# Splitting the first expert pair into two per-expert halves that flow through TensorE, ScalarE and VectorE, with a reordered second pair

A Trainium2 kernel in raw Bass, reviewed for correctness before it was run.

## The reference

~~~python
import numpy as np
import jax
import jax.numpy as jnp
def _softmax(x, axis=-1):
    return jax.nn.softmax(x, axis=axis)
def _gelu(x):
    return jax.nn.gelu(x, approximate=True)
def _silu(x):
    return jax.nn.silu(x)
def _sigmoid(x):
    return jax.nn.sigmoid(x)
def _layernorm(x, axis=-1, eps=1e-05):
    m = jnp.mean(x, axis=axis, keepdims=True)
    v = jnp.var(x, axis=axis, keepdims=True)
    return (x - m) / jnp.sqrt(v + eps)
def _scatter_add(tgt, idx, src, axis=0):
    return tgt.at[idx].add(src)
def _segment_sum(src, seg, n):
    return jax.ops.segment_sum(src, seg, n)
kernel_name = 'mk_early_fusion_d1_tok_img512_r4_da2f59'
def setup_inputs(seed: int=0):
    np.random.seed(seed)
    _w = jnp.asarray
    def _rec_inputs():
        import jax
        import jax.numpy as jnp
        _rk = jax.random.key(seed)
        x = -0.000121822 + 0.999869 * jax.random.normal(jax.random.fold_in(_rk, 1), (128, 3, 196, 196), jnp.float32)
        txt = 0.322801 + 1.18033 * jax.random.normal(jax.random.fold_in(_rk, 2), (128, 128, 128), jnp.float32)
        return (x, txt)
    x, txt = _rec_inputs()
    def _L0_tok_setup():
        import jax, jax.numpy as jnp
        import numpy as np
        B, C, H, N_P, HID = (64, 3, 196, 14, 128)
        P = H // N_P
        IN_DIM = C * P * P
        SEQ = N_P * N_P + 1
        def sinusoidal_position(length, d):
            pos = jnp.arange(length, dtype=jnp.float32)[:, None]
            i = jnp.arange(d)[None, :]
            angle = pos / jnp.power(10000.0, (2 * (i // 2)).astype(jnp.float32) / d)
            return jnp.where(i % 2 == 0, jnp.sin(angle), jnp.cos(angle)).astype(jnp.float32)
        key = jax.random.key(seed)
        k_img, k_w, k_b, k_tok = jax.random.split(key, 4)
        img = jax.random.normal(k_img, (B, C, H, H), dtype=jnp.float32)
        W = jax.random.normal(k_w, (HID, IN_DIM), dtype=jnp.float32) / np.sqrt(IN_DIM)
        b = jax.random.normal(k_b, (HID,), dtype=jnp.float32) * 0.01
        token = jax.random.uniform(k_tok, (1, HID), dtype=jnp.float32)
        pos = sinusoidal_position(SEQ, HID)
        return {'img': img, 'W': W, 'b': b, 'token': token, 'pos': pos}
    _L0_tok_all = _L0_tok_setup()
    _L0_tok_in = {k: v for k, v in _L0_tok_all.items() if k in ('W', 'b', 'token', 'pos')}
    del _L0_tok_all
    def _L0_attn_setup():
        import jax, jax.numpy as jnp
        import numpy as np
        import math
        B, L, D = (2, 512, 128)
        N_SETS, PLANES = (4, 8)
        key = jax.random.key(seed)
        ks = jax.random.split(key, 10)
        s = 1.0 / math.sqrt(D)
        return {'x': jax.random.normal(ks[0], (B, L, D), jnp.float32), 'Wk': jax.random.normal(ks[1], (D, N_SETS * PLANES), jnp.float32) * s, 'bk': jnp.zeros((N_SETS * PLANES,), jnp.float32), 'Wq': jax.random.normal(ks[2], (D, N_SETS * PLANES), jnp.float32) * s, 'bq': jnp.zeros((N_SETS * PLANES,), jnp.float32), 'Wv': jax.random.normal(ks[3], (D, D), jnp.float32) * s, 'bv': jnp.zeros((D,), jnp.float32), 'set_weights': jax.random.normal(ks[4], (N_SETS,), jnp.float32), 'pos_freqs': jax.random.uniform(ks[5], (PLANES,), jnp.float32), 'Wg': jax.random.normal(ks[6], (D, D), jnp.float32) * s, 'bg': jnp.zeros((D,), jnp.float32), 'pos_weight': jax.random.normal(ks[7], (1,), jnp.float32), 'Wo': jax.random.normal(ks[8], (D, D), jnp.float32) * s, 'bo': jnp.zeros((D,), jnp.float32)}
    _L0_attn_all = _L0_attn_setup()
    _L0_attn_in = {k: v for k, v in _L0_attn_all.items() if k in ('Wk', 'bk', 'Wq', 'bq', 'Wv', 'bv', 'set_weights', 'pos_freqs', 'Wg', 'bg', 'pos_weight', 'Wo', 'bo')}
    del _L0_attn_all
    def _L0_ffn_setup():
        import jax, jax.numpy as jnp
        import numpy as np
        E = 64
        K = 2
        D = 128
        H = 64
        NSH = 2
        ROUTE_SCALE = 2.5
        CAP = 256
        STD = 0.02
        key = jax.random.key(seed)
        ks = jax.random.split(key, 8)
        x = jax.random.normal(ks[0], (4, 512, D), dtype=jnp.float32)
        gate_w = jax.random.normal(ks[1], (E, D), dtype=jnp.float32) * STD
        w1 = jax.random.normal(ks[2], (E, D, H), dtype=jnp.float32) * STD
        w3 = jax.random.normal(ks[3], (E, D, H), dtype=jnp.float32) * STD
        w2 = jax.random.normal(ks[4], (E, H, D), dtype=jnp.float32) * STD
        sw1 = jax.random.normal(ks[5], (D, H * NSH), dtype=jnp.float32) * STD
        sw3 = jax.random.normal(ks[6], (D, H * NSH), dtype=jnp.float32) * STD
        sw2 = jax.random.normal(ks[7], (H * NSH, D), dtype=jnp.float32) * STD
        return {'x': x, 'gate_w': gate_w, 'w1': w1, 'w3': w3, 'w2': w2, 'sw1': sw1, 'sw3': sw3, 'sw2': sw2}
    _L0_ffn_all = _L0_ffn_setup()
    _L0_ffn_in = {k: v for k, v in _L0_ffn_all.items() if k in ('gate_w', 'w1', 'w3', 'w2', 'sw1', 'sw3', 'sw2')}
    del _L0_ffn_all
    return {'x': x, 'txt': txt, 'L0_tok_W': _L0_tok_in['W'], 'L0_tok_b': _L0_tok_in['b'], 'L0_tok_token': _L0_tok_in['token'], 'L0_tok_pos': _L0_tok_in['pos'], 'L0_attn_Wk': _L0_attn_in['Wk'], 'L0_attn_bk': _L0_attn_in['bk'], 'L0_attn_Wq': _L0_attn_in['Wq'], 'L0_attn_bq': _L0_attn_in['bq'], 'L0_attn_Wv': _L0_attn_in['Wv'], 'L0_attn_bv': _L0_attn_in['bv'], 'L0_attn_set_weights': _L0_attn_in['set_weights'], 'L0_attn_pos_freqs': _L0_attn_in['pos_freqs'], 'L0_attn_Wg': _L0_attn_in['Wg'], 'L0_attn_bg': _L0_attn_in['bg'], 'L0_attn_pos_weight': _L0_attn_in['pos_weight'], 'L0_attn_Wo': _L0_attn_in['Wo'], 'L0_attn_bo': _L0_attn_in['bo'], 'L0_ffn_gate_w': _L0_ffn_in['gate_w'], 'L0_ffn_w1': _L0_ffn_in['w1'], 'L0_ffn_w3': _L0_ffn_in['w3'], 'L0_ffn_w2': _L0_ffn_in['w2'], 'L0_ffn_sw1': _L0_ffn_in['sw1'], 'L0_ffn_sw3': _L0_ffn_in['sw3'], 'L0_ffn_sw2': _L0_ffn_in['sw2']}
def reference(x, txt, L0_tok_W, L0_tok_b, L0_tok_token, L0_tok_pos, L0_attn_Wk, L0_attn_bk, L0_attn_Wq, L0_attn_bq, L0_attn_Wv, L0_attn_bv, L0_attn_set_weights, L0_attn_pos_freqs, L0_attn_Wg, L0_attn_bg, L0_attn_pos_weight, L0_attn_Wo, L0_attn_bo, L0_ffn_gate_w, L0_ffn_w1, L0_ffn_w3, L0_ffn_w2, L0_ffn_sw1, L0_ffn_sw3, L0_ffn_sw2):
    import jax
    import jax.numpy as jnp
    def _L0_tok_ref(img, W, b, token, pos):
        import jax, jax.numpy as jnp
        import numpy as np
        B, C, H, N_P, HID = (64, 3, 196, 14, 128)
        P = H // N_P
        IN_DIM = C * P * P
        SEQ = N_P * N_P + 1
        def sinusoidal_position(length, d):
            pos = jnp.arange(length, dtype=jnp.float32)[:, None]
            i = jnp.arange(d)[None, :]
            angle = pos / jnp.power(10000.0, (2 * (i // 2)).astype(jnp.float32) / d)
            return jnp.where(i % 2 == 0, jnp.sin(angle), jnp.cos(angle)).astype(jnp.float32)
        Bn = img.shape[0]
        patches = img.reshape(Bn, C, N_P, P, N_P, P)
        patches = patches.transpose(0, 2, 4, 1, 3, 5).reshape(Bn, N_P * N_P, IN_DIM)
        tokens = jnp.einsum('bsd,hd->bsh', patches, W) + b
        cls = jnp.broadcast_to(token[None, :, :], (Bn, 1, HID))
        out = jnp.concatenate([cls, tokens], axis=1) + pos
        return out
    def _L0_attn_ref(x, Wk, bk, Wq, bq, Wv, bv, set_weights, pos_freqs, Wg, bg, pos_weight, Wo, bo):
        import jax, jax.numpy as jnp
        import numpy as np
        import math
        B, L, D = (2, 512, 128)
        N_SETS, PLANES = (4, 8)
        Bx, Lx, Dx = x.shape
        pi = jnp.float32(math.pi)
        key_phase = jnp.tanh(x @ Wk + bk) * pi
        query_phase = jnp.tanh(x @ Wq + bq) * pi
        key_ph = jnp.exp(1j * key_phase.astype(jnp.complex64)).reshape(Bx, Lx, N_SETS, PLANES)
        qry_ph = jnp.exp(1j * query_phase.astype(jnp.complex64)).reshape(Bx, Lx, N_SETS, PLANES)
        V = (x @ Wv + bv).astype(jnp.complex64)
        weights = jax.nn.softmax(set_weights, axis=0)
        total = jnp.zeros((Bx, Lx, Dx), jnp.float32)
        for s in range(N_SETS):
            bound = key_ph[:, :, s, :, None] * V[:, :, None, :]
            memory = jnp.cumsum(bound, axis=1)
            retrieved = (memory * jnp.conj(qry_ph[:, :, s, :, None])).sum(axis=2).real
            total = total + weights[s] * retrieved
        pos = jnp.arange(Lx, dtype=jnp.float32)[:, None]
        pos_phase = pos * pos_freqs * (2.0 * pi)
        pos_ph = jnp.exp(1j * pos_phase.astype(jnp.complex64))
        bound_pos = pos_ph[None, :, :, None] * V[:, :, None, :]
        memory_pos = jnp.cumsum(bound_pos, axis=1)
        retrieved_pos = (memory_pos * jnp.conj(pos_ph)[None, :, :, None]).sum(axis=2).real
        gate = jax.nn.sigmoid(x @ Wg + bg)
        pos_contrib = jax.nn.sigmoid(pos_weight[0]) * retrieved_pos
        total = gate * total + (1.0 - gate) * pos_contrib
        positions = jnp.arange(1, Lx + 1, dtype=jnp.float32)
        norm = jnp.sqrt(positions * PLANES)[None, :, None]
        return x + total / norm @ Wo + bo
    def _L0_ffn_ref(x, gate_w, w1, w3, w2, sw1, sw3, sw2):
        import jax, jax.numpy as jnp
        import numpy as np
        E = 64
        K = 2
        D = 128
        H = 64
        NSH = 2
        ROUTE_SCALE = 2.5
        CAP = 256
        STD = 0.02
        bs, slen, d = x.shape
        xf = x.reshape(-1, d)
        logits = xf @ gate_w.T
        scores = jax.nn.sigmoid(logits.astype(jnp.float32))
        top_scores, top_idx = jax.lax.top_k(scores, K)
        top_scores = top_scores / (top_scores.sum(-1, keepdims=True) + 1e-20)
        top_scores = top_scores * ROUTE_SCALE
        flat_e = top_idx.reshape(-1)
        x_pairs = jnp.repeat(xf, K, axis=0)
        oh = jax.nn.one_hot(flat_e, E, dtype=jnp.int32)
        pos = jnp.take_along_axis(jnp.cumsum(oh, axis=0), flat_e[:, None], axis=1)[:, 0] - 1
        buf = jnp.zeros((E, CAP, d), dtype=xf.dtype).at[flat_e, pos].set(x_pairs, mode='drop')
        h = jax.nn.silu(jnp.einsum('ecd,edh->ech', buf, w1)) * jnp.einsum('ecd,edh->ech', buf, w3)
        y = jnp.einsum('ech,ehd->ecd', h, w2)
        valid = (pos < CAP)[:, None]
        y_pairs = jnp.where(valid, y[flat_e, jnp.minimum(pos, CAP - 1)], 0.0)
        routed = (y_pairs.reshape(-1, K, d) * top_scores[..., None].astype(xf.dtype)).sum(axis=1)
        shared = jax.nn.silu(xf @ sw1) * (xf @ sw3) @ sw2
        return (shared + routed).reshape(bs, slen, d)
    h = _L0_tok_ref(x, L0_tok_W, L0_tok_b, L0_tok_token, L0_tok_pos)
    h = jnp.concatenate([h, txt], axis=1)
    h = h + _L0_attn_ref(_layernorm(h, axis=-1), L0_attn_Wk, L0_attn_bk, L0_attn_Wq, L0_attn_bq, L0_attn_Wv, L0_attn_bv, L0_attn_set_weights, L0_attn_pos_freqs, L0_attn_Wg, L0_attn_bg, L0_attn_pos_weight, L0_attn_Wo, L0_attn_bo)
    h = h + _L0_ffn_ref(_layernorm(h, axis=-1), L0_ffn_gate_w, L0_ffn_w1, L0_ffn_w3, L0_ffn_w2, L0_ffn_sw1, L0_ffn_sw3, L0_ffn_sw2)
    return h
_drawn_inputs = setup_inputs
def setup_inputs(seed=0):
    import zlib
    import numpy as np
    out = dict(_drawn_inputs(seed))
    spreads = {'L0_attn_bk': (0.0, 0.1),
     'L0_attn_bq': (0.0, 0.298),
     'L0_attn_bv': (0.0, 0.1),
     'L0_attn_bg': (0.0, 0.8),
     'L0_attn_bo': (0.0, 0.1)}
    factors = {'L0_tok_b': 7.261,
     'L0_attn_pos_freqs': 8.0,
     'L0_ffn_gate_w': 8.0,
     'L0_ffn_w1': 8.0,
     'L0_ffn_w3': 8.0,
     'L0_ffn_w2': 8.0,
     'L0_ffn_sw1': 8.0,
     'L0_ffn_sw3': 8.0,
     'L0_ffn_sw2': 8.0}
    for name, (base, spread) in spreads.items():
        noise = np.random.default_rng([zlib.crc32(name.encode()), seed]).standard_normal(out[name].shape)
        drawn = base * np.exp(spread * noise) if base else spread * noise
        out[name] = jnp.asarray(drawn.astype(out[name].dtype))
    for name, factor in factors.items():
        out[name] = (out[name] * factor).astype(out[name].dtype)
    return out
~~~

## The kernel before

This version passed the check below.

Parts that the change does not touch are left out, as marked.

~~~python
from contextlib import ExitStack
import numpy as np
import concourse.bass as bass
from concourse import mybir
F32 = mybir.dt.float32
BF16 = mybir.dt.bfloat16
I32 = mybir.dt.int32
U32 = mybir.dt.uint32
ALU = mybir.AluOpType
ACT = mybir.ActivationFunctionType
AX = mybir.AxisListType
B, C, H, G = 128, 3, 196, 14
P = H // G
D = 128
NIMG = G * G + 1
NTXT = 128
L = NIMG + NTXT
SETS, PLANES = 4, 8
HF = SETS * PLANES
E, TOPK, CAP, FH = 64, 2, 256, 64
PAIRS = B // 2
TILE = 128
TILES = [(0, TILE), (TILE, NIMG - TILE), (NIMG, NTXT)]
NT = len(TILES)
T1 = TILES[1][1]
BELOW = [L - i * TILE for i in range(NT)]
BEGIN = [sum(BELOW[0:i]) for i in range(NT + 1)]
CP = C * P
XW = G * H
PATCHES = G * G
CHUNKS = [(0, 5), (5, 5), (10, 4)]
COPIES = 3
SHIFT = 5
KROWS = COPIES * CP
W_COL, E_COL, P_COL, T_COL = D, D + 2, D + 4, D + 6
ROW = D + 7
SLOTS = E * CAP
TOKENS = B * L
SPARE = 4 * TILE
LN_EPS = 1e-5
ROUTE = 2.5
SIG_M1 = 1.0 / (1.0 + float(np.exp(1.0)))
PI_LOW = 3.1415925
TWO_PI = float(np.float32(2.0) * np.float32(np.pi))
# ... lines 45 to 47 left out
ROUND = 1.5 * 2.0**23
FAR = 1.0e6
CONST = {}
# ... lines 51 to 55 left out
CW = _at
CFIRST = CONST["below"][0]
# ... lines 58 to 86 left out
BEHIND = 2
# ... lines 88 to 106 left out
def steps(body, begin, end):
    for k in range(begin, PAIRS + end):
        body(Pair(k))
def wait(eng, sem, pair, back):
    q = pair.back(back)
    if q.runs():
        eng.wait_ge(sem, q.count())
def wait_dma(eng, sems, pair, each, back=0):
    q = pair.back(back)
# ... lines 116 to 118 left out
class Experts:
    def __init__(self, j, m):
        self.j, self.m = j, m
    def number(self):
        return self.j * 4 + self.m
    def next(self):
        return Experts(self.j, self.m + 1)
    @property
# ... lines 127 to 133 left out
def expert_pairs(eng, body):
    for n in range(E // 2):
        body(Experts(n // 4, n % 4))
def wait_expert(eng, sem, pair, back=0, each=1):
    n = pair.number() + (1 - back)
    if not pair.fixed() or n > 0:
        eng.wait_ge(sem, n * each)
def is_first(pair):
    return pair.fixed() and pair.number() == 0
def is_last(pair):
    return pair.fixed() and pair.number() == E // 2 - 1
def program(nc, t, out, slots_d):
    ctx = ExitStack()
    with ctx:
        def sb(name, shape, dt=F32):
            return ctx.enter_context(nc.sbuf_tensor(name, shape, dt))
        def sem(name):
            return ctx.enter_context(nc.semaphore(name))
# ... lines 152 to 250 left out
        def part(*shape):
# ... lines 252 to 254 left out
            names = "abcd"[:len(shape)]
            return a.rearrange(f"p ({' '.join(names)}) -> p {' '.join(names)}", **dict(zip(names, shape)))
        spare = sb("spare", [128, 3])
        rows = part(4, 4, ROW)
        w13 = part(4, 2, 2 * FH)
        w2 = part(4, D)
        xe_t = part(2, 4 * TILE)
        ae = part(2, CAP)
        ge = part(2, CAP)
        ecur = sb("ecur", [128, 2, 4])
        esel = part(4)
        ewd = part(4)
        ewm = part(4)
        ew = sb("ew", [128, 2, 4])
        epd = part(4)
        esum = part(4)
        edif = part(4)
        epm = part(4)
        esame = part(4)
        eplace = sb("eplace", [128, 4])
        emate = sb("emate", [128, 4])
        ekept = sb("ekept", [128, 4])
        edump = sb("edump", [128, 4])
        emove = sb("emove", [128, 4])
        etokf = sb("etokf", [128, 2, 4])
        etok = sb("etok", [128, 4, 4], I32)
        ye = part(4, 4, D)
        ysum = part(4, 4, D)
        mate = sb("mate", [128, 4, 4, CAP])
        bank = ctx.enter_context(nc.psum_tensor("bank", [128, 8, 512], F32))
        s_const, s_wload, s_init, s_small = sem("s_const"), sem("s_wload"), sem("s_init"), sem("s_small")
        s_zero = sem("s_zero")
        s_late, s_wtok = sem("s_late"), sem("s_wtok")
        s_pre_v, s_pre_a, s_pre_p, s_pre_pe = sem("s_pre_v"), sem("s_pre_a"), sem("s_pre_p"), sem("s_pre_pe")
        s_setup, s_mask, s_wraw = sem("s_setup"), sem("s_mask"), sem("s_wraw")
        s_xin, s_txt, s_store = sems("s_xin"), sems("s_txt"), sems("s_store")
        s_scat = [sem(f"s_scat{x}") for x in range(4)]
        s_spread = [sems(f"s_spread{n}") for n in range(COPIES)]
        names = """pe_tok pe_th pe_tx pe_k pe_v pe_g pe_sc pe_pf pe_pa0 pe_pa1 pe_ta0 pe_ta1 pe_tx2 pe_f1a  pe_lgt  pe_f3b pe_lg pe_wo pe_o
            v_ht  v_st1 v_mm v_dd v_vs v_ve v_nb v_v v_ma v_mb v_w v_u v_tot v_hb  v_h2 v_st2
             v_max v_lohi v_imax v_idx v_hot v_both v_bp v_c2 v_c4 v_run v_pick v_place v_over v_slot v_fin
              v_sg  v_sinv
            a_d0 a_d1 a_d2 a_h a_xh a_xt a_th a_abs a_sin a_qs a_g a_x2 a_x2t a_lgt a_sl a_lg a_small
            p_rs""".split()
        S = {n: sem(n) for n in names}
        enames = """e_tr e_xt e_z e_silu e_g e_y0 e_sel e_wd e_wm e_w e_cur e_ya e_yb e_comb e_sum
            e_rows e_prep e_psum e_same e_pm e_place e_mate e_mt e_kept e_move e_tok""".split()
        X = {n: sem(n) for n in enames}
        e_load = [sem(f"e_load{i}") for i in range(4)]
        e_add = sems("e_add")
        block = ctx.enter_context(nc.Block())
        N_W = 5
        N_SMALL = 4
        N_LATE = 4 + 2 + 6 + 3
        def first_columns(eng, n):
            b0, count = CHUNKS[n]
            return eng.tensor_copy(cols[:, b0:b0 + count, :], raw[:, 0, :].rearrange("p (t b) -> p b t", b=P)[:, b0:b0 + count, :])
        colr = lambda n: t[n].rearrange("(h o) -> h o", o=1)
        row = lambda n, w: t[n].rearrange("(o h) -> o h", o=1).to_broadcast([128, w])
        @block.sync
        def _(sp):
            def empty_slots(n):
                pieces = SLOTS // 1024
                if n == 0:
                    sp.wait_ge(s_pre_p, 3)
                if 0 <= n < pieces:
                    sp.dma_start(slots_d.rearrange("(n p i) r -> n p i r", p=128, i=8)[n], init_rows[:, :, :]).then_inc(s_init, 16)
                if n == pieces:
                    sp.dma_start(out[TOKENS:TOKENS + SPARE, :].rearrange("(i p) d -> p i d", p=128), init_rows[:, 0:4, 0:D])\
                        .then_inc(s_init, 16)
            def load(q):
                if q.c == 2:
                    sp.wait_ge(S["a_d0"], 1)
                    sp.wait_ge(S["a_d1"], 1)
                    sp.wait_ge(S["a_d2"], 1)
                for i in range(2):
                    one = t["x"][2 * q.c + i:2 * q.c + i + 1]
                    for c in range(C):
                        src = one[:, c].rearrange("o (g r) w -> r (o g) w", r=P)
                        dst = raw[i * CP + c * P:i * CP + (c + 1) * P, q.u, :].rearrange("r (g w) -> r g w", w=H)
                        sp.dma_start(dst, src).then_inc(s_xin[q.u], 16)
            def text(q):
                wait(sp, S["v_hb"], q, 2)
                txt = t["txt"][2 * q.c:2 * q.c + 2]
                sp.dma_start(h[:, q.u, :, 2, :], txt.rearrange("s p d -> p s d")).then_inc(s_txt[q.u], 16)
# ... lines 340 to 359 left out
            def body(k):
# ... lines 361 to 364 left out
                if n1.runs():
                    if not first(n1):
                        text(n1)
                empty_slots((k.c + 1) * 4 + 0)
# ... lines 369 to 402 left out
            def weights(q):
                n, b = q.number(), q.load
                wait_expert(sp, X["e_y0"], q, 4)
                one = lambda v: (v[n:n + 1] if q.fixed() else v[bass.ds(n, 1)])
                for i in range(2):
                    sp.dma_start(w13[:, b, i, :].rearrange("p (e h) -> p e h", e=2),
                                 one(w13_v[i]).rearrange("o d e h -> (o d) e h")).then_inc(e_load[b], 16)
                sp.dma_start(w2[:, b, :], one(w2_v).rearrange("o k d -> (o k) d")).then_inc(e_load[b], 16)
            def fetch(q):
                n, b = q.number(), q.load
                wait_expert(sp, X["e_tr"], q, 4)
                wait_expert(sp, X["e_prep"], q, 4)
                wait_expert(sp, X["e_tok"], q, 4)
                one = lambda v: (v[n:n + 1] if q.fixed() else v[bass.ds(n, 1)])
                sp.dma_start(rows[:, b, :, :], one(rows_v).rearrange("o p q r -> (o p) q r")).then_inc(e_load[b], 16)
                if not (q.fixed() and q.j == 0):
                    weights(q)
# ... lines 420 to 488 left out
        def _(act):
# ... lines 490 to 537 left out
            def image_rows(k):
                act.wait_ge(S["pe_th"], k.count())
                a.activation(h[:, k.u, :, 0:2, :], bank[:, 3, :].rearrange("p (s t d) -> p s t d", s=2, t=2),
                             ACT.Copy).then_inc(S["a_h"], 1)
            def normal_2(z):
                act.wait_ge(S["v_nb"], z.back(-BEHIND).count())
# ... lines 544 to 549 left out
            def columns_2(z):
                act.wait_ge(S["pe_tx2"], z.count())
                a.activation(x2_t[:, :, :], bank[:, 1:3, 0:L], ACT.Copy).then_inc(S["a_x2t"], 1)
            def normal_1(k):
                act.wait_ge(S["v_nb"], k.count())
# ... lines 555 to 558 left out
            def logit_columns(z):
                act.wait_ge(S["pe_lgt"], z.count())
                a.activation(lg_t[:, :], bank[:, 2, 0:L], ACT.Copy).then_inc(S["a_lgt"], 1)
            def shared_silu(z):
                act.wait_ge(S["pe_f1a"], z.count())
                a.activation(sl[:, :, :], bank[:, 0:2, 0:L], ACT.Silu).then_inc(S["a_sl"], 1)
            def columns_1(k):
                act.wait_ge(S["pe_tx"], k.count())
                if first(k):
                    act.wait_ge(s_setup, 1)
                a.activation(x_t[:, :, :], bank[:, 1:3, 0:L], ACT.Copy).then_inc(S["a_xt"], 1)
            def logit_rows(z):
                act.wait_ge(S["pe_lg"], z.count())
                a.activation(lg[:, :, :].rearrange("p (s t) e -> p t s e", s=2),
                             bank[:, 6, 0:2 * NT * E].rearrange("p (t s e) -> p t s e", s=2, e=E), ACT.Copy).then_inc(S["a_lg"], 1)
            def angles(k):
                act.wait_ge(S["pe_k"], k.count())
# ... lines 576 to 585 left out
            def weighted_halves(k):
                act.wait_ge(S["a_sin"], k.count())
                for s in range(2):
                    key, query = slice(64 * s, 64 * s + 32), slice(64 * s + 32, 64 * s + 64)
                    a.activation(kq[query, k.u, 0, :], kq[key, k.u, 2, :], ACT.Identity, scale=wcol[key, 4:5])
                    ins = a.activation(kq[key, k.u, 1, :], kq[query, k.u, 2, :], ACT.Identity, scale=wcol[query, 4:5])
# ... lines 592 to 597 left out
            def score_parts(z):
                act.wait_ge(S["v_lohi"], z.count())
                a.activation(slo[:, :, :], lo[:, :, :], ACT.Silu)
                a.activation(thi[:, :, :], hi[:, :, :], ACT.Tanh, scale=0.5).then_inc(S["a_small"], 1)
            def body(k):
# ... lines 603 to 607 left out
                if n1.runs():
                    if not early(n1, 2):
                        turn_columns_2(n1)
                if p4.runs():
                    score_parts(p4)
                if p2.runs():
                    weighted_halves(p2)
                if p4.runs():
                    shared_silu(p4)
                if n1.runs():
                    if not early(n1, 1):
                        turn_columns_1(n1)
                if p1.runs():
                    normal_1(p1)
                if p3.runs():
                    normal_2(p3)
                if p1.runs():
                    columns_1(p1)
                if k.runs():
                    image_rows(k)
                if p3.runs():
                    columns_2(p3)
                if n1.runs():
                    if not early(n1, 0):
                        turn_columns_0(n1)
                if p1.runs():
                    angles(p1)
                if p3.runs():
                    logit_columns(p3)
                if p1.runs():
                    distance(p1)
                if p3.runs():
                    logit_rows(p3)
                if p1.runs():
                    waves(p1)
                    gate(p1)
            steps(body, -1, 4)
            def expert(q):
                wait_expert(act, X["e_tr"], q)
                wait_expert(act, X["e_z"], q, 2)
                a.activation(xe_t[:, q.u, :], bank[:, q.u, :], ACT.Copy).then_inc(X["e_xt"], 1)
                wait_expert(act, X["e_z"], q)
                wait_expert(act, X["e_g"], q, 2)
                a.activation(ae[:, q.u, :], bank[:, 2 + q.u, 0:CAP], ACT.Silu).then_inc(X["e_silu"], 1)
            expert_pairs(act, expert)
        @block.tensor
        def _(pe):
            mm = nc.tensor.matmul
            tr = nc.tensor.transpose
            pe.wait_ge(s_const, 16)
            pe.wait_ge(s_pre_v, 1)
            for m in range(SHIFT):
                ins = tr(bank[0:KROWS, (4, 6)[m // 4], (m % 4) * D:(m % 4 + 1) * D], w_pad[:, m, :], ident)
            ins.then_inc(s_pre_pe, 1)
            pe.wait_ge(s_wload, 16 * N_W)
            tr(bank[:, 0, 0:TILE], pos_raw[:, 0, :], ident)
            tr(bank[:, 0, TILE:NIMG], pos_raw[0:T1, 1, :], ident[0:T1, 0:T1])
            tr(bank[:, 1, 0:E], gate_raw[:, :], ident[0:E, 0:E]).then_inc(s_pre_pe, 1)
            def position_products():
                pe.wait_ge(s_pre_a, 3)
                mm(bank[:, 2, 0:L], feat[:, 0:TILE], feat[:, :], start=True, stop=True)
                mm(bank[:, 7, 0:L - TILE], feat[:, TILE:2 * TILE], feat[:, TILE:L], start=True, stop=False,
                   skip_group_check=True)
                mm(bank[:, 7, BELOW[1]:BELOW[1] + BELOW[2]], feat[:, NIMG:L], feat[:, 2 * TILE:L], start=False, stop=True,
                   skip_group_check=True).then_inc(s_pre_pe, 1)
            def token(k):
                wait_dma(pe, s_spread[0], k, 2)
                wait_dma(pe, s_spread[1], k, 2)
                wait_dma(pe, s_spread[2], k, 2)
                wait(pe, S["a_g"], k, 2)
                if first(k):
                    pe.wait_ge(s_wtok, 1)
                for m in range(SHIFT):
                    r = slice(0, KROWS if m + (COPIES - 1) * SHIFT < P else KROWS - CP)
                    ins = mm(bank[:, 5, 0:2 * PATCHES], w_tok[r, m, :], xk[r, k.u, :, m, :],
                             start=(m == 0), stop=(m == SHIFT - 1))
                ins.then_inc(S["pe_tok"], 1)
            def gates(y):
                pe.wait_ge(S["v_v"], y.count())
                for s in range(2):
                    ins = mm(bank[:, 4 + s, 0:L], wg[:, :], x_t[:, s, :], start=True, stop=True)
                ins.then_inc(S["pe_g"], 1)
            def token_rows(k):
                pe.wait_ge(S["v_ht"], k.count())
                for s in range(2):
                    for i in range(2):
                        ins = tr(bank[:, 3, (2 * s + i) * D:(2 * s + i + 1) * D], h_t[:, s, i * TILE:(i + 1) * TILE], ident)
                ins.then_inc(S["pe_th"], 1)
            def shared_out(w):
                wait(pe, S["v_ht"], w, -4)
                for s in range(2):
                    for i, (t0, _) in enumerate(TILES):
                        ins = mm(bank[:, 4 + s, i * D:(i + 1) * D], su[:, s, t0:t0 + TILE], sw2[:, :], start=True, stop=True)
                ins.then_inc(S["pe_o"], 1)
            def scores(y):
# ... lines 703 to 705 left out
                for i, (t0, _) in enumerate(TILES):
                    for s in range(2):
                        r = slice(64 * s, 64 * s + 64)
                        b = (6, 1)[s]
                        at = 0 if i < 2 else BELOW[1]
                        dst = bank[:, b + (i > 0), at:at + BELOW[i]]
                        ins = mm(dst, kq[r, y.u, 0, t0:t0 + TILE], kq[r, y.u, 1, i * TILE:L], start=(i < 2), stop=(i != 1),
                                 skip_group_check=True)
                ins.then_inc(S["pe_sc"], 1)
            def counts(w):
# ... lines 716 to 721 left out
                mm(halves[:, :, :, :], ones[:, :],
                   cum[:, w.u, :, :].rearrange("p j (o e) -> p j o e", o=1).to_broadcast([128, NT, 2, E]),
                   start=False, stop=True).then_inc(S["pe_pf"], 1)
            def position_out(y, s):
                for i in range(NT):
# ... lines 727 to 752 left out
            def shared_3b(z):
                wait(pe, S["v_fin"], z, 1)
                wait(pe, S["a_g"], z, -2)
                mm(bank[:, 4, 0:L], sw3[:, :], x2_t[:, 1, :], start=True, stop=True).then_inc(S["pe_f3b"], 1)
            def shared_1a(z):
                mm(bank[:, 0, 0:L], sw1[:, :], x2_t[:, 0, :], start=True, stop=True).then_inc(S["pe_f1a"], 1)
            def logits(z):
                pe.wait_ge(S["a_x2t"], z.count())
# ... lines 761 to 836 left out
                if p3.runs():
                    transpose_2(p3)
                if p1.runs():
                    values(p1)
                    angles(p1)
                if p3.runs():
                    logits(p3)
            steps(body, 0, 4)
            def turn(q):
                pe.wait_ge(e_load[q.load], (q.j + (q.m // 4 + 1)) * 64)
                wait_expert(pe, X["e_xt"], q, 2)
                for i in range(4):
                    ins = tr(bank[:, q.u, i * TILE:(i + 1) * TILE], rows[:, q.load, i, 0:D], ident)
                ins.then_inc(X["e_tr"], 1)
            def hidden(q):
                wait_expert(pe, X["e_xt"], q)
                wait_expert(pe, X["e_g"], q, 2)
                for i in range(2):
                    for e in range(2):
                        ins = mm(bank[64 * e:64 * e + 64, 2 + q.u, i * CAP:(i + 1) * CAP],
                                 w13[:, q.load, i, e * FH:(e + 1) * FH], xe_t[:, q.u, e * CAP:(e + 1) * CAP],
                                 start=True, stop=True)
                ins.then_inc(X["e_z"], 1)
            def result(q):
                wait_expert(pe, X["e_g"], q)
                wait_expert(pe, X["e_tok"], q, 2)
                wait_expert(pe, X["e_ya"], q, 2)
                wait_expert(pe, X["e_yb"], q, 2)
                for i in range(2):
                    for e in range(2):
                        r = slice(64 * e, 64 * e + 64)
                        ins = mm(bank[:, 4 + 2 * e + q.u, i * D:(i + 1) * D], ge[r, q.u, i * TILE:(i + 1) * TILE],
                                 w2[r, q.load, :], start=True, stop=True)
                ins.then_inc(X["e_y0"], 1)
            def combine(q, back):
                u, b = (q.m - back) % 2, (q.m - back) % 4
                wait_expert(pe, X["e_mt"], q, back)
                wait_expert(pe, X["e_tok"], q, back)
                wait_expert(pe, X["e_yb"], q, back + 2)
                wait_expert(pe, X["e_ya"], q, back + 1)
                last = is_last(q) and back == 0
                for e, to in ((0, 6 + u), (1, 4 + (1 - u)))[0:1 if last else 2]:
                    for i in range(2):
                        for m in (2 * e, 2 * e + 1):
                            ins = mm(bank[:, to, CAP + i * D:CAP + (i + 1) * D], mate[:, b, m, i * TILE:(i + 1) * TILE],
                                     ye[:, b, m, :], start=(m == 2 * e), stop=(m == 2 * e + 1))
                ins.then_inc(X["e_comb"], 1)
            def expert(q):
                if is_first(q):
                    turn(q)
                    hidden(q)
                if not is_last(q):
                    turn(q.next())
                if not is_first(q):
                    combine(q, 1)
                result(q)
                if not is_last(q):
                    hidden(q.next())
                else:
                    combine(q, 0)
            expert_pairs(pe, expert)
        @block.vector
        def _(dve):
            vv = nc.vector
            TS, TT, STT = vv.tensor_scalar, vv.tensor_tensor, vv.scalar_tensor_tensor
            chain = [0]
            def link(ins):
                chain[0] += 1
                ins.then_inc(s_zero, 1)
                dve.wait_ge(s_zero, chain[0])
            vv.memset(w_pad[:, SHIFT - 1, (COPIES - 1) * CP:KROWS], 0.0)
            vv.memset(h_t[:, :, NIMG:2 * TILE], 0.0)
            vv.memset(cum[:, 0, 0, :], 0.0)
            vv.memset(ones[:, :], 1.0)
            vv.memset(half_pi[:, :], float(np.pi / 2))
            for i in range(4):
                vv.memset(ecur[:, 1, i:i + 1], float(i // 2 - 2))
            for u in range(2):
                vv.memset(st[:, u, 2 * NT:4 * NT, :], 1.0)
            link(vv.memset(feat[:, :], 0.0))
            dve.wait_ge(s_xin[0], 16 * 2 * C)
            first_columns(vv, 1).then_inc(S["a_d1"], 1)
            dve.wait_ge(s_wraw, 16)
            for n in range(COPIES):
                cols = min(SHIFT, P - n * SHIFT)
                ins = vv.tensor_copy(w_pad[:, 0:cols, n * CP:(n + 1) * CP],
                                     w_raw[:, :, n * SHIFT:n * SHIFT + cols].rearrange("h a b -> h b a"))
            ins.then_inc(s_pre_v, 1)
            dve.wait_ge(s_const, 16)
            for x in range(4):
                TS(xs[:, x, :, T_COL], cst("tok"), 2.0 * L * (x - 4), None, ALU.add)
            dve.wait_ge(s_pre_pe, 1)
            for m in range(SHIFT):
                ins = vv.tensor_copy(w_tok[:, m, :], bank[0:KROWS, (4, 6)[m // 4], (m % 4) * D:(m % 4 + 1) * D])
            ins.then_inc(s_wtok, 1)
            dve.wait_ge(s_pre_pe, 2)
            TS(pos_t[:, 1:NIMG], bank[:, 0, 1:NIMG], b_col[:, :], None, ALU.add)
            for s in range(2):
                TS(h_t[:, s, 0:1], bank[:, 0, 0:1], tok_col[:, :], None, ALU.add)
            vv.tensor_copy(gate_t[:, :], bank[:, 1, 0:E])
            l_row = cst("pos", 40)
            dve.wait_ge(s_small, 16 * N_SMALL)
            link(vv.reduce_max(wcol[:, 0:1], setw[:, :], AX.X))
            TS(setx[:, 0:SETS], setw[:, :], wcol[:, 0:1], None, ALU.subtract).then_inc(s_pre_v, 1)
            link(TS(ph[:, 0, :], l_row, freq[:, :], TWO_PI, ALU.mult, ALU.mult))
            link(TS(ph[:, 1, :], ph[:, 0, :], float(1 / (2 * np.pi)), None, ALU.mult))
            link(TS(ph[:, 2, :], ph[:, 1, :], ROUND, None, ALU.add))
            link(TS(ph[:, 1, :], ph[:, 2, :], -ROUND, None, ALU.add))
            link(STT(ph[:, 2, :], ph[:, 1, :], -TP1, ph[:, 0, :], ALU.mult, ALU.add))
            link(STT(ph[:, 3, :], ph[:, 1, :], -TP2, ph[:, 2, :], ALU.mult, ALU.add))
            link(STT(ph[:, 2, :], ph[:, 1, :], -TP3, ph[:, 3, :], ALU.mult, ALU.add))
            link(TS(ph[:, 0, :], ph[:, 2, :], cst("dpos", 40), None, ALU.subtract))
            link(STT(ph[:, 3, :], ph[:, 0, :], -1.0, ph[:, 0, :], ALU.mult, ALU.max))
            link(TS(ph[:, 2, :], ph[:, 3, :], -1.0, float(np.pi / 2), ALU.mult, ALU.add))
            TS(ph[:, 1, :], ph[:, 2, :], -PI_LOW, PI_LOW, ALU.max, ALU.min).then_inc(s_pre_v, 1)
            dve.wait_ge(s_pre_a, 2)
            link(vv.reciprocal(wcol[:, 3:4], wcol[:, 1:2]))
            link(TS(setx[:, 2 * SETS:3 * SETS], setx[:, SETS:2 * SETS], wcol[:, 3:4], None, ALU.mult))
            link(TT(setx[:, 3 * SETS:4 * SETS], setx[:, 2 * SETS:3 * SETS], cst("sel"), ALU.mult))
            link(vv.reduce_sum(wcol[:, 4:5], setx[:, 3 * SETS:4 * SETS], AX.X))
            link(TS(wcol[:, 5:6], wcol[:, 2:3], 1.0, None, ALU.add))
            link(vv.reciprocal(wcol[:, 6:7], wcol[:, 5:6]))
            def finish_setup():
                dve.wait_ge(s_mask, 16)
                vv.tensor_copy(below[:, :], cst("below"))
                dve.wait_ge(s_late, 16 * N_LATE)
                TS(bg_half[:, :], bg_col[:, :], 0.5, None, ALU.mult)
                dve.wait_ge(s_pre_pe, 3)
                link(STT(pos_a[:, 0:L], bank[:, 2, 0:L], wcol[:, 6:7], cst("maskn")[:, 0:L], ALU.mult, ALU.mult))
                link(STT(pos_a[:, L:], bank[:, 7, 0:BELOW[1] + BELOW[2]], wcol[:, 6:7], cst("maskn")[:, L:], ALU.mult, ALU.mult))
                vv.memset(wcol[:, 7:8], 0.0).then_inc(s_setup, 1)
            def moments(q):
                wait(dve, S["v_st1"], q, 0)
# ... lines 970 to 979 left out
            def scaled(q):
                dve.wait_ge(S["v_vs"], q.count())
                TS(ve[:, q.u], vs[:, :], 1.0 / D, LN_EPS, ALU.mult, ALU.add).then_inc(S["v_ve"], 1)
            def bias_scale(q):
                dve.wait_ge(S["p_rs"], q.count())
# ... lines 985 to 1048 left out
            def over_full(w):
# ... lines 1050 to 1052 left out
                TS(over[:, :, :], place, CAP - 0.5, FAR, ALU.is_gt, ALU.mult)
                STT(slotf[:, :, :], expert, float(CAP), place, ALU.mult, ALU.add).then_inc(S["v_over"], 1)
            def slots(w):
                dve.wait_ge(S["v_over"], w.count())
# ... lines 1057 to 1090 left out
            def low_high(z):
                dve.wait_ge(S["v_max"], z.count())
                TS(lo[:, :, :], top[:, :, 0:2], -1.0, None, ALU.min)
                TS(hi[:, :, :], top[:, :, 0:2], -1.0, None, ALU.max).then_inc(S["v_lohi"], 1)
            def second_stats(y):
                dve.wait_ge(S["v_h2"], y.count())
# ... lines 1097 to 1114 left out
            def score_inverse(z):
                vv.reciprocal(sinv[:, :], ssum[:, :]).then_inc(S["v_sinv"], 1)
            def gate_weights(z):
                dve.wait_ge(S["v_sinv"], z.count())
# ... lines 1119 to 1191 left out
            steps(body, 0, 4)
            def prepare(q):
                col = lambda c: rows[:, q.load, :, c]
                u = q.u
                dve.wait_ge(e_load[q.load], (q.j + (q.m // 4 + 1)) * 64)
                wait_expert(dve, X["e_prep"], q, 1)
                TS(ecur[:, u, :], ecur[:, 1 - u, :], 2.0, None, ALU.add).then_inc(X["e_cur"], 1)
                TT(esum[:, :], col(E_COL), col(E_COL + 1), ALU.add).then_inc(X["e_sum"], 1)
                TT(ewd[:, :], col(W_COL), col(W_COL + 1), ALU.subtract).then_inc(X["e_wd"], 1)
# ... lines 1201 to 1203 left out
                wait_expert(dve, X["e_sum"], q)
                STT(edif[:, :], ecur[:, u, :], -2.0, esum[:, :], ALU.mult, ALU.add).then_inc(X["e_psum"], 1)
                wait_expert(dve, X["e_wd"], q)
                wait_expert(dve, X["e_sel"], q)
                TT(epm[:, :], esel[:, :], epd[:, :], ALU.mult).then_inc(X["e_pm"], 1)
                TT(ewm[:, :], esel[:, :], ewd[:, :], ALU.mult).then_inc(X["e_wm"], 1)
                wait_expert(dve, X["e_psum"], q)
                TS(esame[:, :], edif[:, :], 1.0, -1000.0, ALU.is_equal, ALU.mult).then_inc(X["e_same"], 1)
                wait_expert(dve, X["e_pm"], q)
                TT(eplace[:, :], epm[:, :], col(P_COL), ALU.add).then_inc(X["e_place"], 1)
                wait_expert(dve, X["e_wm"], q)
                TT(ew[:, u, :], ewm[:, :], col(W_COL + 1), ALU.add).then_inc(X["e_w"], 1)
                TT(edump[:, :], cst("dump")[:, 0:4], col(T_COL), ALU.subtract)
                wait_expert(dve, X["e_place"], q)
                wait_expert(dve, X["e_same"], q)
                STT(emate[:, :], eplace[:, :], 1000.0, esame[:, :], ALU.add, ALU.add).then_inc(X["e_mate"], 1)
                wait_expert(dve, X["e_mate"], q)
                TS(ekept[:, :], emate[:, :], CAP - 0.5, None, ALU.is_lt).then_inc(X["e_kept"], 1)
                wait_expert(dve, X["e_comb"], q, 4)
                for i in range(4):
                    ins = TS(mate[:, q.load, i, :], cst("iota"), emate[:, i:i + 1], None, ALU.is_equal)
                ins.then_inc(X["e_mt"], 1)
                wait_expert(dve, X["e_kept"], q)
                TT(emove[:, :], ekept[:, :], edump[:, :], ALU.mult).then_inc(X["e_move"], 1)
                wait_expert(dve, X["e_move"], q)
                TT(etokf[:, u, :], emove[:, :], col(T_COL), ALU.add).then_inc(X["e_prep"], 1)
            def gated(q):
                wait_expert(dve, X["e_silu"], q)
                wait_expert(dve, X["e_y0"], q, 2)
                TT(ge[:, q.u, :], ae[:, q.u, :], bank[:, 2 + q.u, CAP:2 * CAP], ALU.mult).then_inc(X["e_g"], 1)
            def weighted(q):
                wait_expert(dve, X["e_w"], q)
                wait_expert(dve, X["e_y0"], q)
                wait_expert(dve, e_add[0], q, 4, 32)
                wait_expert(dve, e_add[1], q, 4, 32)
                for i in range(4):
                    TS(ye[:, q.load, i, :], bank[:, 4 + 2 * (i // 2) + q.u, (i % 2) * D:(i % 2 + 1) * D],
                       ew[:, q.u, i:i + 1], None, ALU.mult)
                wait_expert(dve, X["e_prep"], q)
                vv.tensor_copy(etok[:, q.load, :], etokf[:, q.u, :]).then_inc(X["e_tok"], 1)
            def finish_even(q):
                wait_expert(dve, X["e_tok"], q)
                if is_first(q):
                    vv.tensor_copy(ysum[:, q.load, 0:2, :], ye[:, q.load, 0:2, :]).then_inc(X["e_ya"], 1)
                    return
                wait_expert(dve, X["e_comb"], q, 1)
                TT(ysum[:, q.load, 0:2, :], bank[:, 4 + q.u, CAP:CAP + 2 * D].rearrange("p (i d) -> p i d", d=D),
                   ye[:, q.load, 0:2, :], ALU.add).then_inc(X["e_ya"], 1)
            def finish_odd(q, back):
                u, b = (q.m - back) % 2, (q.m - back) % 4
                wait_expert(dve, X["e_comb"], q, back)
                TT(ysum[:, b, 2:4, :], bank[:, 6 + u, CAP:CAP + 2 * D].rearrange("p (i d) -> p i d", d=D),
                   ye[:, b, 2:4, :], ALU.add).then_inc(X["e_yb"], 1)
            def expert(q):
                if is_first(q):
                    prepare(q)
                    gated(q)
                    weighted(q)
                    finish_even(q)
                if not is_last(q):
                    prepare(q.next())
                if not is_first(q):
                    finish_odd(q, 1)
                if not is_last(q):
                    gated(q.next())
                if not is_first(q):
                    weighted(q)
                    finish_even(q)
                if is_last(q):
                    finish_odd(q, 0)
            expert_pairs(dve, expert)
_INS = ['x', 'txt', 'L0_tok_W', 'L0_tok_b', 'L0_tok_token', 'L0_tok_pos', 'L0_attn_Wk', 'L0_attn_bk', 'L0_attn_Wq',
        'L0_attn_bq', 'L0_attn_Wv', 'L0_attn_bv', 'L0_attn_set_weights', 'L0_attn_pos_freqs', 'L0_attn_Wg',
        'L0_attn_bg', 'L0_attn_pos_weight', 'L0_attn_Wo', 'L0_attn_bo', 'L0_ffn_gate_w', 'L0_ffn_w1', 'L0_ffn_w3',
        'L0_ffn_w2', 'L0_ffn_sw1', 'L0_ffn_sw3', 'L0_ffn_sw2']
def build(nc, arrays):
    t = {n: nc.dram_tensor(f"in_{n}", a.shape, F32, kind="ExternalInput").ap() for n, a in arrays.items()}
    out = nc.dram_tensor("out_rows", (TOKENS + SPARE, D), F32, kind="ExternalOutput").ap()
    slots_d = nc.dram_tensor("slot_rows", (SLOTS, ROW), F32, kind="Internal").ap()
    program(nc, t, out, slots_d)
def kernel(**inputs):
    import concourse.bacc as _bacc
    from concourse.bass_utils import run_bass_kernel_spmd as _run
    nc = _bacc.Bacc("TRN2", target_bir_lowering=False, num_devices=1)
    arrays = {n: np.ascontiguousarray(inputs[n]) for n in _INS}
    arrays["consts"] = constants()
    build(nc, arrays)
    r = _run(nc, [{f"in_{n}": a for n, a in arrays.items()}], core_ids=[0])
    return r.results[0]["out_rows"][0:TOKENS].reshape(B, L, D)
~~~

## The change

The expert phase starts cold: for pair 0 nothing overlaps, so each engine waits for the whole previous stage. The change gives pair 0 its own `opening` on three engines, which runs transpose, copy, hidden product, SiLU, gating and output product one expert at a time, with extra `F` semaphores for the first half. The first even half of `ysum` is computed straight from PSUM, so its scatter-add can start earlier. For pair 1 the combine and the odd finish move ahead of the next preparation, guarded by a new `e_ye` semaphore.

~~~diff
--- before.py
+++ after.py
@@ -297,10 +297,11 @@
             a_d0 a_d1 a_d2 a_h a_xh a_xt a_th a_abs a_sin a_qs a_g a_x2 a_x2t a_lgt a_sl a_lg a_small
             p_rs""".split()
         S = {n: sem(n) for n in names}
         enames = """e_tr e_xt e_z e_silu e_g e_y0 e_sel e_wd e_wm e_w e_cur e_ya e_yb e_comb e_sum
-            e_rows e_prep e_psum e_same e_pm e_place e_mate e_mt e_kept e_move e_tok""".split()
+            e_rows e_ye e_prep e_psum e_same e_pm e_place e_mate e_mt e_kept e_move e_tok""".split()
         X = {n: sem(n) for n in enames}
+        F = {n: sem("f_" + n) for n in ("tr", "xt", "z", "silu", "g", "y0")}
         e_load = [sem(f"e_load{i}") for i in range(4)]
         e_add = sems("e_add")
         block = ctx.enter_context(nc.Block())
         N_W = 5
@@ -641,9 +642,21 @@
                 if p1.runs():
                     waves(p1)
                     gate(p1)
             steps(body, -1, 4)
+            def opening():
+                act.wait_ge(F["tr"], 1)
+                a.activation(xe_t[:, 0, 0:CAP], bank[:, 0, 0:CAP], ACT.Copy).then_inc(F["xt"], 1)
+                act.wait_ge(X["e_tr"], 1)
+                a.activation(xe_t[:, 0, CAP:2 * CAP], bank[:, 0, CAP:2 * CAP], ACT.Copy).then_inc(X["e_xt"], 1)
+                act.wait_ge(F["z"], 1)
+                a.activation(ae[0:FH, 0, :], bank[0:FH, 2, 0:CAP], ACT.Silu).then_inc(F["silu"], 1)
+                act.wait_ge(X["e_z"], 1)
+                a.activation(ae[FH:2 * FH, 0, :], bank[FH:2 * FH, 2, 0:CAP], ACT.Silu).then_inc(X["e_silu"], 1)
             def expert(q):
+                if is_first(q):
+                    opening()
+                    return
                 wait_expert(act, X["e_tr"], q)
                 wait_expert(act, X["e_z"], q, 2)
                 a.activation(xe_t[:, q.u, :], bank[:, q.u, :], ACT.Copy).then_inc(X["e_xt"], 1)
                 wait_expert(act, X["e_z"], q)
@@ -869,8 +882,10 @@
                                  w2[r, q.load, :], start=True, stop=True)
                 ins.then_inc(X["e_y0"], 1)
             def combine(q, back):
                 u, b = (q.m - back) % 2, (q.m - back) % 4
+                if q.number() == 1:
+                    pe.wait_ge(X["e_ye"], 1)
                 wait_expert(pe, X["e_mt"], q, back)
                 wait_expert(pe, X["e_tok"], q, back)
                 wait_expert(pe, X["e_yb"], q, back + 2)
                 wait_expert(pe, X["e_ya"], q, back + 1)
@@ -880,15 +895,39 @@
                         for m in (2 * e, 2 * e + 1):
                             ins = mm(bank[:, to, CAP + i * D:CAP + (i + 1) * D], mate[:, b, m, i * TILE:(i + 1) * TILE],
                                      ye[:, b, m, :], start=(m == 2 * e), stop=(m == 2 * e + 1))
                 ins.then_inc(X["e_comb"], 1)
+            def opening():
+                pe.wait_ge(e_load[0], 64)
+                for e in range(2):
+                    for i in (2 * e, 2 * e + 1):
+                        ins = tr(bank[:, 0, i * TILE:(i + 1) * TILE], rows[:, 0, i, 0:D], ident)
+                    ins.then_inc((F["tr"], X["e_tr"])[e], 1)
+                for e in range(2):
+                    pe.wait_ge((F["xt"], X["e_xt"])[e], 1)
+                    for i in range(2):
+                        ins = mm(bank[64 * e:64 * e + 64, 2, i * CAP:(i + 1) * CAP], w13[:, 0, i, e * FH:(e + 1) * FH],
+                                 xe_t[:, 0, e * CAP:(e + 1) * CAP], start=True, stop=True)
+                    ins.then_inc((F["z"], X["e_z"])[e], 1)
+                for e in range(2):
+                    r = slice(64 * e, 64 * e + 64)
+                    pe.wait_ge((F["g"], X["e_g"])[e], 1)
+                    for i in range(2):
+                        ins = mm(bank[:, 4 + 2 * e, i * D:(i + 1) * D], ge[r, 0, i * TILE:(i + 1) * TILE], w2[r, 0, :],
+                                 start=True, stop=True)
+                    ins.then_inc((F["y0"], X["e_y0"])[e], 1)
             def expert(q):
                 if is_first(q):
-                    turn(q)
-                    hidden(q)
+                    opening()
+                    turn(q.next())
+                    hidden(q.next())
+                    return
+                second = q.number() == 1
+                if second:
+                    combine(q, 1)
                 if not is_last(q):
                     turn(q.next())
-                if not is_first(q):
+                if not second:
                     combine(q, 1)
                 result(q)
                 if not is_last(q):
                     hidden(q.next())
@@ -1253,17 +1292,39 @@
                 u, b = (q.m - back) % 2, (q.m - back) % 4
                 wait_expert(dve, X["e_comb"], q, back)
                 TT(ysum[:, b, 2:4, :], bank[:, 6 + u, CAP:CAP + 2 * D].rearrange("p (i d) -> p i d", d=D),
                    ye[:, b, 2:4, :], ALU.add).then_inc(X["e_yb"], 1)
+            def opening(q):
+                for e in range(2):
+                    r = slice(64 * e, 64 * e + 64)
+                    dve.wait_ge((F["silu"], X["e_silu"])[e], 1)
+                    TT(ge[r, 0, :], ae[r, 0, :], bank[r, 2, CAP:2 * CAP], ALU.mult).then_inc((F["g"], X["e_g"])[e], 1)
+                wait_expert(dve, X["e_prep"], q)
+                vv.tensor_copy(etok[:, 0, :], etokf[:, 0, :]).then_inc(X["e_tok"], 1)
+                dve.wait_ge(F["y0"], 1)
+                wait_expert(dve, X["e_w"], q)
+                for i in range(2):
+                    ins = TS(ysum[:, 0, i, :], bank[:, 4, i * D:(i + 1) * D], ew[:, 0, i:i + 1], None, ALU.mult)
+                ins.then_inc(X["e_ya"], 1)
+                for i in range(2):
+                    TS(ye[:, 0, i, :], bank[:, 4, i * D:(i + 1) * D], ew[:, 0, i:i + 1], None, ALU.mult)
+                wait_expert(dve, X["e_y0"], q)
+                for i in range(2, 4):
+                    ins = TS(ye[:, 0, i, :], bank[:, 6, (i - 2) * D:(i - 1) * D], ew[:, 0, i:i + 1], None, ALU.mult)
+                ins.then_inc(X["e_ye"], 1)
             def expert(q):
+                second = q.number() == 1
                 if is_first(q):
                     prepare(q)
-                    gated(q)
-                    weighted(q)
-                    finish_even(q)
+                    opening(q)
+                    prepare(q.next())
+                    gated(q.next())
+                    return
+                if second:
+                    finish_odd(q, 1)
                 if not is_last(q):
                     prepare(q.next())
-                if not is_first(q):
+                if not second:
                     finish_odd(q, 1)
                 if not is_last(q):
                     gated(q.next())
                 if not is_first(q):
~~~

## The check

The check is the build for the chip, then a run in the instruction-level simulator with its race detector on. The run must end, and the outputs must be finite and agree with the reference within bounds. The ways it can end:

A. it passes
B. a data race: two accesses to the same memory (SBUF, PSUM or DRAM) that nothing orders, a PSUM bank conflict among them
C. a semaphore race: a wait that different increments can meet, or an increment or clear that is not ordered with a wait and can change what the wait sees
D. deadlock or hang: instructions wait on each other for ever, whether the build finds the cycle, the simulator stops, or the run times out
E. NaN or inf turns up in an output or on the way
F. wrong values: finite, but they differ from the reference by more than the check allows
G. a read of memory that was never written or still holds another tile's data, or an access out of bounds
H. the build refuses the kernel: no space, an operand or instruction that the hardware rules do not allow, or a check of the builder such as low-precision accumulation
I. the chip stops the program with an error

## The review, before the run

**Bank 0, the place that deserves least trust.** `opening` on TensorE transposes chunks 0 and 1 into `bank[:, 0, 0:256]` and raises `F["tr"]`. With no wait it then transposes chunks 2 and 3 into `bank[:, 0, 256:512]` and raises `X["e_tr"]`.

ScalarE does `act.wait_ge(F["tr"], 1)` and reads `bank[:, 0, 0:CAP]`. The columns are disjoint, so no bytes are shared. However, 512 fp32 columns are exactly one 2 KiB bank, and both sides use all 128 partitions.

TensorE's next wait is on `F["xt"]`, after all four transposes. Nothing orders the ScalarE read against transposes 2 and 3, and the overlap is the purpose of the split. The Trainium skill's PSUM page says that two engines on one bank and one 32-partition quadrant collide even at disjoint columns.

The old code avoided this: one `e_tr` followed all four transposes, and only then was `bank[:, q.u, :]` read. The old `result` also waits for `e_ya` and `e_yb` two pairs back. Those finishes read columns 256:512 of the banks, while `result` writes 0:256. Those waits make sense only as bank protection.

**Bank 2.** TensorE writes partitions 64–127 while ScalarE, then VectorE, read partitions 0–63. These are different quadrants, which the same page allows. Within one half, z → SiLU → gate is a chain through `F["z"]`/`F["silu"]` or `e_z`/`e_silu`. Safe unless the checker ignores partitions.

**Banks 4 and 6.** Half 0 goes to bank 4 and half 1 to bank 6. VectorE reads bank 4 after `F["y0"]` while bank 6 is written, and reads bank 6 after `e_y0`. These are separate banks.

**`e_tok` now precedes `ye`.**
- `combine(1, 1)` reads `ye[:, 0]` and writes bank 6, columns 256:512. The added `pe.wait_ge(X["e_ye"], 1)` covers both hazards.
- `result(2)` needs the bank 4 and 6 reads finished. Its waits `e_tok` ≥ 1, `e_ya` ≥ 1 and `e_yb` ≥ 1 suffice, since `e_yb` 1 comes from `finish_odd(1, 1)`, after the whole opening.
- `finish_odd(1, 1)` reads `ye` that VectorE wrote. `e_comb` ≥ 1 implies `e_ye`, so the same-engine read-after-write is ordered.
- `etok` is copied before `ysum` and `e_ya`, so a consumer waiting on `e_ya` still sees it.

**Counts.** Each of `e_tr`, `e_xt`, `e_z`, `e_silu`, `e_g` and `e_y0` still rises once for pair 0, at the second half; each `F` rises once and is waited at 1. `turn(2)` needs `e_xt` ≥ 1, `hidden(2)` needs `e_g` ≥ 1, the ScalarE copy for pair 2 needs `e_z` ≥ 1, and `gated(2)` needs `e_y0` ≥ 1. All of these mean both halves are done, because each engine completes in order.

**Deadlock.**
- TensorE: opening, `turn(1)`, `hidden(1)`, `combine(1, 1)`, `turn(2)`, `result(1)`.
- VectorE: `prepare(0)`, opening, `prepare(1)`, `gated(1)`, `finish_odd(1, 1)`, `prepare(2)`.
- `combine(1, 1)` needs `e_ye`, `e_mt` and `e_tok` at 1, all set in VectorE's first trip. `gated(1)` needs `e_silu` 2, which needs only `hidden(1)`. No cycle.

**Buffers.** The halves of `xe_t`, `ae` and `ge` are disjoint by columns or partitions. `weighted(4)` still waits on `e_add`, and `mate[:, 0]` is rewritten only after `e_comb` ≥ 1. The shared arena is entered behind the same `e_load[0]` ≥ 64.

**Shapes and numerics.** The half products match `hidden` and `result` with `u = 0`. `ysum[:, 0, 0:2]` is the same product that was previously copied from `ye`. Seven more semaphores on the visible list stay below the 256 on the core, of which some are reserved.

Chances: A 0.18, B 0.74, C 0.01, D 0.02, E 0.01, F 0.01, G 0.01, H 0.01, I 0.01.
Forecast: B

## The result

The version failed with a data race.

~~~text
PsumBankConflict: PSUM bank conflict (core 0): Activation READ(bank) and the earlier PE WRITE(bank) both use PSUM bank 0, partitions 0-31, and nothing orders them: the earlier instruction is PE instruction #4687 and engine Activation is only synchronized with PE instructions through #4685. Two engines may not access one 2048-byte PSUM bank within the same 32-partition quadrant at the same time, reads included and whether or not their bytes overlap (here partitions 0-127 on PE and 0-127 on Activation): the bank is one single-ported RAM per partition and the hardware does not arbitrate. On trn2 the NEFF runs to completion and NRT reports TRAINIUM_NC_ERROR_TYPE_PSUM_COLLISION (NRT_EXEC_COMPLETED_WITH_ERR, code 1004), a colliding read can return corrupted data and a colliding Activation or DVE write is mostly dropped; measured for every pairing of a PE write, an Activation read or write and a DVE read or write in one block, clean across quadrants and across banks. Order the two with a semaphore wait, or put them on different banks. (neuron-cc's scheduler fences such pairs, in a pass concourse does not run; Tile serializes the accesses to each PSUM bank.)
Prior Instruction I-14322 :  PE Matmult out=[dt.float32@bank_set+384:[[4096, 128], [1, 128]]] in=[dt.float32@const_set:[[1461, 128], [1, 128]], dt.float32@img_set+405:[[12152, 128], [1, 128]]] start_tensor_calc=True stop_tensor_calc=True is_transpose=True tile_size=(128, 128) tile_position=(0, 0)  update:S[e_tr]++1
Current Instruction I-7793 : ACT Activation wait:S[f_tr]>=1 out=[dt.float32@img_set+3696:[[12152, 128], [1, 256]]] in=[dt.float32@bank_set:[[4096, 128], [1, 256]], 0, 1, 0] func=ActivationFunctionType.Copy  update:S[f_xt]++1
~~~

## The repair

A later version passed the same check. Against the failing version:

~~~diff
--- before.py
+++ after.py
@@ -641,19 +641,19 @@
                     logit_rows(p3)
                 if p1.runs():
                     waves(p1)
                     gate(p1)
             steps(body, -1, 4)
             def opening():
                 act.wait_ge(F["tr"], 1)
                 a.activation(xe_t[:, 0, 0:CAP], bank[:, 0, 0:CAP], ACT.Copy).then_inc(F["xt"], 1)
                 act.wait_ge(X["e_tr"], 1)
-                a.activation(xe_t[:, 0, CAP:2 * CAP], bank[:, 0, CAP:2 * CAP], ACT.Copy).then_inc(X["e_xt"], 1)
+                a.activation(xe_t[:, 0, CAP:2 * CAP], bank[:, 1, CAP:2 * CAP], ACT.Copy).then_inc(X["e_xt"], 1)
                 act.wait_ge(F["z"], 1)
                 a.activation(ae[0:FH, 0, :], bank[0:FH, 2, 0:CAP], ACT.Silu).then_inc(F["silu"], 1)
                 act.wait_ge(X["e_z"], 1)
                 a.activation(ae[FH:2 * FH, 0, :], bank[FH:2 * FH, 2, 0:CAP], ACT.Silu).then_inc(X["e_silu"], 1)
             def expert(q):
                 if is_first(q):
                     opening()
                     return
                 wait_expert(act, X["e_tr"], q)
@@ -894,19 +894,19 @@
                     for i in range(2):
                         for m in (2 * e, 2 * e + 1):
                             ins = mm(bank[:, to, CAP + i * D:CAP + (i + 1) * D], mate[:, b, m, i * TILE:(i + 1) * TILE],
                                      ye[:, b, m, :], start=(m == 2 * e), stop=(m == 2 * e + 1))
                 ins.then_inc(X["e_comb"], 1)
             def opening():
                 pe.wait_ge(e_load[0], 64)
                 for e in range(2):
                     for i in (2 * e, 2 * e + 1):
-                        ins = tr(bank[:, 0, i * TILE:(i + 1) * TILE], rows[:, 0, i, 0:D], ident)
+                        ins = tr(bank[:, e, i * TILE:(i + 1) * TILE], rows[:, 0, i, 0:D], ident)
                     ins.then_inc((F["tr"], X["e_tr"])[e], 1)
                 for e in range(2):
                     pe.wait_ge((F["xt"], X["e_xt"])[e], 1)
                     for i in range(2):
                         ins = mm(bank[64 * e:64 * e + 64, 2, i * CAP:(i + 1) * CAP], w13[:, 0, i, e * FH:(e + 1) * FH],
                                  xe_t[:, 0, e * CAP:(e + 1) * CAP], start=True, stop=True)
                     ins.then_inc((F["z"], X["e_z"])[e], 1)
                 for e in range(2):
                     r = slice(64 * e, 64 * e + 64)
~~~

## Which parts matter

Each of these was run through the same check:

- only the part of the repair at lines 650 to 650 (from `a.activation(xe_t[:, 0, CAP:2 * CAP], bank[:, 0, CAP:2 * CAP], ACT.Cop`) of the failing version: failed with a data race, as before
- only the part of the repair at lines 903 to 903 (from `ins = tr(bank[:, 0, i * TILE:(i + 1) * TILE], rows[:, 0, i, 0:D], iden`) of the failing version: read memory that it had not written, or went out of bounds ("RuntimeError: Attempt to read data for psum tensor bank (id: 1) accessed memory that's partially uninitialized")

## Why

The fault is in the TensorE `opening`. Its first loop writes all four transposes of pair 0 into one bank, `ins = tr(bank[:, 0, i * TILE:(i + 1) * TILE], rows[:, 0, i, 0:D], ident)`. It raises `F["tr"]` after chunk 1 and `X["e_tr"]` after chunk 3. No wait stands between the two halves.

ScalarE's `opening` does `act.wait_ge(F["tr"], 1)` and then reads `bank[:, 0, 0:CAP]`. That wait covers chunks 0 and 1 only. TensorE's next wait is on `F["xt"]`, after the fourth transpose, so it does not hold chunks 2 and 3 back either. So the first copy does not wait for chunks 2 and 3, and they do not wait for the first copy.

The message fits line by line. The prior instruction writes `bank_set+384`, which is column 3 × 128, so it is chunk 3. Its input is at `img_set+405`, which is 3 × 135 with `ROW` = 135. It carries `update:S[e_tr]++1`.

The current instruction waits for `f_tr` and reads 256 columns from column 0, so it is the first half's copy. TensorE's order is chunk 1, chunk 2, chunk 3. Chunk 3 is #4687, so chunk 1 is #4685, exactly the point through which ScalarE is said to be synchronized.

The columns do not overlap: 0 to 255 are read and 256 to 511 are written. Bank 0 holds 512 fp32 columns, and both instructions use all 128 partitions. The rule is per bank and quadrant, so disjoint columns are no defence.

The repair sends half `e` to bank `e`. The transposes become `tr(bank[:, e, i * TILE:(i + 1) * TILE], ...)`, and the second copy reads `bank[:, 1, CAP:2 * CAP]`. While ScalarE reads bank 0, TensorE now fills bank 1.

Both banks are safe afterwards. `turn(1)` writes bank 1 only after TensorE has waited for `X["e_xt"]` in `opening`, so the copy out of bank 1 is over. Bank 0 is next written by `turn(2)`, which waits for `e_xt` ≥ 1. This is a cure, not a silencing: the two accesses no longer share a bank, and the overlap of the halves is kept.

The runs of single parts show that the lines belong together.

- With only the ScalarE line changed, the race stays, because the first copy still reads bank 0 while chunks 2 and 3 are written there.
- With only the TensorE line changed, the second copy still reads `bank[:, 0, CAP:2 * CAP]`, which `opening` no longer writes before that copy. The run ended on a read of partly unwritten memory.

The TensorE line therefore removes the conflict, and the ScalarE line follows the data to its new place.

"Partially" fits an earlier writer such as `mm(bank[:, 0, 0:L], ...)` in `shared_1a`. `L` is 325, so that writer leaves columns 325 to 511 unwritten. Lines are left out, so this remains an inference. The message names the tensor `bank`, not the failing column.

The rest of the change is unchanged in the version that passed: the partition split of bank 2, the early `combine` for pair 1, `e_ye`, and the `ysum` computed from PSUM. None of it has to do with the fault.

A wait for `F["xt"]` on TensorE before chunk 2 would also order the pair, at the cost of the overlap. That is not run. The evidence does not settle which order the two accesses would take on hardware.

## On a chip

It can do harm on a chip: the Trainium skill's PSUM page reports that a TensorE write and a ScalarE read in one bank and quadrant raise `PSUM_COLLISION` (status 1004) even at disjoint columns, and that the colliding read mostly returns wrong data. Here `xe_t` for the first expert would be filled from such a read. Whether the two really coincide in a given run depends on timing that nothing shown measures.

## The review in hindsight

The review named the cause and the right letter. The deciding step was to look past the columns: "The columns are disjoint, so no bytes are shared. However, 512 fp32 columns are exactly one 2 KiB bank, and both sides use all 128 partitions." It then looked for a wait on either side and found that TensorE's next wait is "on `F["xt"]`, after all four transposes". That agrees with the tool's finding: nothing orders ScalarE's read with the later PE write in bank 0.

Comparing with the old code helped too: one `e_tr` after all four transposes, then one read of the whole bank.

The hedge on bank 2, "Safe unless the checker ignores partitions", is settled by the repaired version. It keeps that split between partitions 0–63 and 64–127 and passes.

## What to carry to other kernels

When one stage is split into halves so that two engines overlap, check where both halves lie in PSUM, not only whether their bytes overlap. A semaphore raised after the first half does not order the reader against the second half. Check whether the second half shares a bank and quadrant with that read and, if it does, whether a wait orders the two. When a half is moved to a new bank, move its reader in the same edit: here the writer alone gave an unwritten read, and the reader alone left the race.
